# A change to a kernel

A Trainium2 kernel in raw Bass for eight cores. Each change is traced through the code before it is run; then its result is given, and at the end why.

## The inputs

From the reference program:

~~~python
kernel_name = 'mk_sandwich_d1_jaxref_1024_7beb0c'
def setup_inputs(seed: int = 0):
    np.random.seed(seed)
    _w = jnp.asarray
    def _L0_attn_setup():
        import jax, jax.numpy as jnp
        import numpy as np
        NUM_HEADS = 16
        HEAD_DIM = 64
        DIM = NUM_HEADS * HEAD_DIM
        SCALE = HEAD_DIM ** (-0.25)
        key = jax.random.key(seed)
        ks = jax.random.split(key, 6)
        B, L = (2, 2048)
        s = DIM ** (-0.5)
        return {'x': jax.random.normal(ks[0], (B, L, DIM), dtype=jnp.float32), 'Wq': jax.random.normal(ks[1], (DIM, DIM), dtype=jnp.float32) * s, 'Wk': jax.random.normal(ks[2], (DIM, DIM), dtype=jnp.float32) * s, 'Wv': jax.random.normal(ks[3], (DIM, DIM), dtype=jnp.float32) * s, 'Wo': jax.random.normal(ks[4], (DIM, DIM), dtype=jnp.float32) * s, 'bo': jnp.zeros((DIM,), dtype=jnp.float32)}
    _L0_attn_in = _L0_attn_setup()
    def _L0_ffn_setup():
        import jax, jax.numpy as jnp
        import numpy as np
        D_IN, D_HID = (1024, 4096)
        def _ternary(key, shape):
            return jax.random.randint(key, shape, -1, 2).astype(jnp.float32)
        def _tlin(x, w, s):
            return jnp.einsum('bsi,oi->bso', x, w) * s
        key = jax.random.key(seed)
        ks = jax.random.split(key, 12)
        inv = lambda fan: 1.0 / np.sqrt(fan).astype(np.float32)
        return {'x': jax.random.normal(ks[0], (4, 2048, D_IN), dtype=jnp.float32), 'w1_w': _ternary(ks[1], (D_HID, D_IN)), 'w1_s': jax.random.uniform(ks[2], (D_HID,), dtype=jnp.float32) * inv(D_IN), 'w2_w': _ternary(ks[3], (D_HID, D_IN)), 'w2_s': jax.random.uniform(ks[4], (D_HID,), dtype=jnp.float32) * inv(D_IN), 'h1_w': _ternary(ks[5], (D_HID, D_HID)), 'h1_s': jax.random.uniform(ks[6], (D_HID,), dtype=jnp.float32) * inv(D_HID), 'h2_w': _ternary(ks[7], (D_HID, D_HID)), 'h2_s': jax.random.uniform(ks[8], (D_HID,), dtype=jnp.float32) * inv(D_HID), 'w3_w': _ternary(ks[9], (D_IN, D_HID)), 'w3_s': jax.random.uniform(ks[10], (D_IN,), dtype=jnp.float32) * inv(D_HID)}
    _L0_ffn_in = _L0_ffn_setup()
    _d = {
        "L0_attn_x": _L0_attn_in["x"],
        "L0_attn_Wq": _L0_attn_in["Wq"],
        "L0_attn_Wk": _L0_attn_in["Wk"],
        "L0_attn_Wv": _L0_attn_in["Wv"],
        "L0_attn_Wo": _L0_attn_in["Wo"],
        "L0_attn_bo": _L0_attn_in["bo"],
        "L0_ffn_w1_w": _L0_ffn_in["w1_w"],
        "L0_ffn_w1_s": _L0_ffn_in["w1_s"],
        "L0_ffn_w2_w": _L0_ffn_in["w2_w"],
        "L0_ffn_w2_s": _L0_ffn_in["w2_s"],
        "L0_ffn_h1_w": _L0_ffn_in["h1_w"],
        "L0_ffn_h1_s": _L0_ffn_in["h1_s"],
        "L0_ffn_h2_w": _L0_ffn_in["h2_w"],
        "L0_ffn_h2_s": _L0_ffn_in["h2_s"],
        "L0_ffn_w3_w": _L0_ffn_in["w3_w"],
        "L0_ffn_w3_s": _L0_ffn_in["w3_s"],
    }
    _x0 = _d["L0_attn_x"]
    _d["L0_attn_x"] = jax.random.normal(jax.random.fold_in(jax.random.key(seed), 1), (8, 4096, 1024), dtype=_x0.dtype)
    del _x0
    return _d
~~~

## The kernel

This version passes the check below. Parts that the changes do not touch are left out, as marked.

~~~python
import contextlib
import numpy as np
import concourse.bass as bass
import concourse.mybir as mybir
from concourse.bass_utils import run_bass_kernel_spmd
F32 = mybir.dt.float32
BF16 = mybir.dt.bfloat16
I32 = mybir.dt.int32
AF = mybir.ActivationFunctionType
ALU = mybir.AluOpType
EPS = 1e-5
T, D, HID, NHP = 4096, 1024, 4096, 8
DC = D // 128
HC = HID // 128
NU = T // 128
NB = T // 512
NP = NB * NHP
BPP = 16
NK = NP * BPP
NSLOT = 5
def make_order():
    base = []
    def group(key, n):
        base.append(("mm", key, n))
    def point(*what):
        base.append(("at",) + what)
    for u in range(4):
        base.append(("T", u))
    for g in range(NB):
        todo = [("K", 0, g)] + [("V", 0, 4 * g + i) for i in range(4)]
        if g == 0:
            todo.append(("Q", 0, 0))
        for i, key in enumerate(todo):
            group(key, DC)
            if g + 1 < NB and i < 4:
                base.append(("T", 4 * (g + 1) + i))
    late = [("Q", hp, g) for g in (2, 3, 4, 5) for hp in range(NHP)]
    early = [("Q", hp, g) for g in (1, 6, 7) for hp in range(NHP)]
    for key in [("K", 1, g) for g in range(6)]:
        group(key, DC)
    for hp in range(NHP):
        point("pair", hp)
        todo = []
        if hp < NHP - 1:
            todo += [("K", hp + 1, g) for g in range(0 if hp else 6, NB)] + [("Q", hp + 1, 0)]
        if hp < 3:
            todo += [("V", 1, c) for c in range(11 * hp, min(11 * hp + 11, NU))]
        else:
            n = 2 if hp < NHP - 1 else 16
            todo += early[2 * (hp - 3):2 * (hp - 3) + n]
        for key in todo:
            group(key, DC)
    for key in late[:8]:
        group(key, DC)
    late = late[8:]
    for b in range(NB + 1):
        def between(i):
            if b:
                group(("W", b - 1, i // 4, i % 4), HC)
            else:
                for key in late[3 * i:3 * i + 3]:
                    group(key, DC)
        if b < NB:
            point("z", b)
            for oh in range(2):
                for t in range(4):
                    group(("Z", b, oh, t), NHP)
            point("zst", b, 0)
            for i in range(8):
                between(i)
                if i in (2, 3, 4, 5):
                    group(("X", b, i - 2), 1)
                if i < 3:
                    point("zst", b, i + 1)
                if i < 4:
                    point("res", b, i)
                if 1 <= i < 5:
                    point("ln2", b, i - 1)
        else:
            for i in range(8):
                between(i)
            break
        if b:
            point("ln3", b - 1)
        for s in range(HC // 4 + 1):
            if s < HC // 4:
                for i in range(4):
                    group(("U", b, 4 * s + i), DC)
            if s:
                for i in range(4):
                    group(("G", b, 4 * s - 4 + i), DC)
                if b and s <= 4:
                    point("fin", b - 1, s - 1)
        for s in range(2):
            for oc in range(HC):
                group(("H", b, s, oc), HC)
    point("ln3", NB - 1)
    for t in range(4):
        point("fin", NB - 1, t)
    z_at, h_at, pair_at, p = {}, {}, [], 0
    for it in base:
        if it[0] == "mm":
            if it[1][0] == "H" and it[1][2:] == (0, 0):
                h_at[it[1][1]] = p
            p += it[2]
        elif it[:2] == ("at", "z"):
            z_at[it[2]] = p
        elif it[:2] == ("at", "pair"):
            pair_at.append(p)
    fall = []
    lead = 12
    for b in range(NB):
        gap = 16 if b else 10
        end = z_at[b] - lead * gap - 16
        if b == 0:
            to = [pair_at[0]] + [p + 3 * DC for p in pair_at[1:]] + [end]
            for hp in range(NHP):
                fall += [to[hp] + i * (to[hp + 1] - to[hp]) // BPP for i in range(BPP)]
        else:
            n = NHP * BPP - lead
            fall += [h_at[b - 1] + i * (end - h_at[b - 1]) // n for i in range(n)]
        fall += [end + i * gap for i in range(lead)]
    order, p, k = [], 0, 0
    due, after = [], []
    def bursts():
        nonlocal k
        while k < len(fall) and fall[k] <= p:
            order.append(("B", k))
            for a in after:
                order.append(("at", "scale", a))
            after.clear()
            if k >= BPP and k % BPP == 3:
                due.append(k // BPP - 1)
            k += 1
    for it in base:
# ... lines 136 to 143 left out
        for j in range(it[2]):
            n = len(order)
            if k < len(fall) and fall[k] <= p:
                if j > lo:
                    order.append(("mm", it[1], lo, j))
# ... lines 149 to 151 left out
        order.append(("mm", it[1], lo, it[2]))
    assert k == len(fall) and not due and not after
    return order
GROUP_LEN = {"K": DC, "Q": DC, "V": DC, "Z": NHP, "X": 1, "N": 1, "U": DC, "G": DC,
             "H": HC, "W": HC}
def build_program():
    ORDER = make_order()
    FX, EVN, kq, KQ = {}, {}, 0, {}
    n_act = n_dve = 0
    for it in ORDER:
        if it[0] == "mm" and it[3] == GROUP_LEN[it[1][0]]:
            key = it[1]
            FX[key] = len(FX)
            if key[0] in "KQVN":
                n_act += 1
                EVN[key] = n_act
                if key[0] in "KQ":
                    KQ[key] = kq
                    kq += 1
            else:
                n_dve += 1
                EVN[key] = n_dve
    BY_FX = {i: key for key, i in FX.items()}
    WB = {}
# ... lines 176 to 180 left out
    USES = {}
    SLABS = []
    def slab_of(key, j):
        kind = key[0]
        if kind == "Z":
            return key[1], "wo", key[2]
        if kind == "U":
            return key[1], "w1", key[2] // 4
        if kind == "G":
            return key[1], "w2", key[2] // 4
        if kind == "H":
            return key[1], ("h1", "h2")[key[2]], key[3]
        return key[1], "w3", key[2] * 4 + j // 8
    for it in ORDER:
        if it[0] == "mm" and it[1][0] in "ZUGHW":
            for j in range(it[2], it[3]):
                use = slab_of(it[1], j)
                if use not in USES:
                    USES[use] = len(SLABS)
                    SLABS.append(None)
                SLABS[USES[use]] = (use[1:], it[1], j)
    FIRST = {}
# ... lines 203 to 206 left out
    def keep_block(what):
        return WB[what] % 3 if what[0] not in ("wo", "w3") else 0
    def from_input(n):
        return SLABS[n][1][1] <= keep_block(SLABS[n][0])
    def kept(n):
        return SLABS[n][1][1] == keep_block(SLABS[n][0])
    def n_kept(n):
        return sum(kept(i) for i in range(n % NSLOT, n + 1, NSLOT))
    nc = bass.Bass("TRN2", target_bir_lowering=False)
    x_h = nc.dram_tensor("x", [T, D], F32, kind="ExternalInput").ap()
    wk_h = nc.dram_tensor("Wk", [128, NHP * D], F32, kind="ExternalInput").ap()
    wq_h = nc.dram_tensor("Wq", [128, NHP * D], F32, kind="ExternalInput").ap()
    wv_h = nc.dram_tensor("Wv", [2, 128, DC * 512], F32, kind="ExternalInput").ap()
    bo_h = nc.dram_tensor("bo", [D], F32, kind="ExternalInput").ap()
    w_h = {"wo": nc.dram_tensor("Wo", [2, 128, 4096], F32, kind="ExternalInput").ap()}
    for nm, n in (("w1", HC // 4), ("w2", HC // 4), ("h1", HC), ("h2", HC), ("w3", 8)):
        w_h[nm] = nc.dram_tensor(nm + "w", [n, 128, 4096], F32, kind="ExternalInput").ap()
    scl_h = {nm: nc.dram_tensor(nm + "s", [128, HC], F32, kind="ExternalInput").ap()
             for nm in ("w1", "w2", "h1", "h2")}
    w3s_h = nc.dram_tensor("w3s", [D], F32, kind="ExternalInput").ap()
    out_h = nc.dram_tensor("out", [T, D], F32, kind="ExternalOutput").ap()
    k_s = nc.dram_tensor("k_s", [NHP, 128, T], BF16, kind="Internal").ap()
    q_s = nc.dram_tensor("q_s", [NHP, 128, T], BF16, kind="Internal").ap()
    v_s = nc.dram_tensor("v_s", [NHP, 128, T], BF16, kind="Internal").ap()
    y_s = nc.dram_tensor("y_s", [T, D], F32, kind="Internal").ap()
    wb_s = nc.dram_tensor("wb_s", [len(WB), 128, 4096], BF16, kind="Internal").ap()
    with contextlib.ExitStack() as top:
        top.enter_context(nc.allow_low_precision(reason="bf16 matmul operand staging"))
        base = (nc.sbuf_base + 31) // 32 * 32
        top.enter_context(nc.sbuf_tensor("arena", [128, 207 * 512], BF16))
        def at(name, cols, dt, kb):
            return nc.alloc_sbuf_tensor_at(name, [128, cols], dt, offset=base + int(kb * 1024))
        def sem(name):
            return top.enter_context(nc.semaphore(name))
# ... lines 241 to 244 left out
        acc = at("acc", 1024, F32, 46)
        hi, lo = at("hi", 1024, BF16, 50), at("lo", 1024, BF16, 52)
        oS, rs = at("oS", 512, F32, 54), at("rs", 512, F32, 56)
        oT = at("oT", NHP * 512, BF16, 58)
        lnT = at("lnT", DC * 512, BF16, 66)
        HBa = at("HBa", HC * 512, BF16, 74)
        HBb = at("HBb", HC * 512, BF16, 106)
        ftm = at("ftm", 4 * D, F32, 106)
        zb = [at(f"zb{t}", D, F32, 122 + 4 * t) for t in range(4)]
        tmpg = [at(f"tmpg{i}", 2048, F32, 122 + 8 * i) for i in range(2)]
        slab = [at(f"slab{i}", 4096, BF16, 138 + 8 * i) for i in range(NSLOT)]
        stmp = [at(f"stmp{i}", 2048, BF16, 178 + 4 * i) for i in range(2)]
        htmp = [at(f"htmp{i}", 1024, F32, 178 + 4 * i) for i in range(2)]
        xy = [at(f"xy{i}", D, F32, 186 + 4 * i) for i in range(2)]
        bo_sb, s3b = at("bo_sb", D, F32, 194), at("s3b", D, F32, 198)
        lnT1 = [at(f"lnT1_{g}", DC * 512, BF16, 74 + 8 * g) for g in range(NB)]
        wk, wq = at("wk", NHP * D, BF16, 138), at("wq", NHP * D, BF16, 162)
        wv = at("wv", DC * 512, BF16, 154)
        xr = [at(f"xr{i}", D, F32, 4 * i) for i in range(8)]
        l2tm = [at("l2tm0", D, BF16, 178), at("l2tm1", D, BF16, 180)]
        kst = [at(f"kst{i}", 512, BF16, 182 + i) for i in range(4)]
        vst = [at("vst0", 2048, BF16, 66), at("vst1", 2048, BF16, 70)]
        scl = {nm: at(f"scl_{nm}", HC, F32, 202 + i / 8)
               for i, nm in enumerate(("w1", "w2", "h1", "h2"))}
        ident = at("ident", 128, BF16, 202.5)
        ones = at("ones", 64, BF16, 202.75)
        iden_i = at("iden_i", 128, I32, 203)
        cst = at("cst", 8, F32, 203.5)
        bst1 = at("bst1", 12, F32, 204)
        bstz = at("bstz", 12, F32, 204 + 1 / 16)
        bst2 = at("bst2", 12, F32, 204 + 2 / 16)
        bst3 = at("bst3", 12, F32, 204 + 3 / 16)
        mv1 = at("mv1", 8, F32, 204 + 4 / 16)
        rs1 = at("rs1", 8, F32, 204 + 5 / 16)
        mvz = at("mvz", 8, F32, 204 + 6 / 16)
# ... lines 280 to 284 left out
        PS = top.enter_context(nc.psum_tensor("PS", [128, 8 * 512], F32))
        def bank(i):
            return PS[:, i * 512:(i + 1) * 512]
        def bank16(i):
            return bank(i).bitcast(BF16)
        def gbank(key):
            return 6 + FX[key] % 2
        iota_done, consts_done = sem("iota_done"), sem("consts_done")
        x_ld = [sem(f"x_ld{i}") for i in range(8)]
        s1_st, s1_v, s1_a, s1_r, ln1_n = (sem("s1_st"), sem("s1_v"), sem("s1_a"), sem("s1_r"),
                                          sem("ln1_n"))
        t1_tr, t1_ev = sem("t1_tr"), sem("t1_ev")
        wk_ld = [sem("wk_ld0"), sem("wk_ld")]
        wq_ld = [sem("wq_ld0"), sem("wq_ld")]
        wv_ld = sem("wv_ld")
        slab_st = [sem(f"slab_st{i}") for i in range(NSLOT)]
        slab_ld = [sem(f"slab_ld{i}") for i in range(NSLOT)]
        g_mm, a_ev, d_ev, w_free = sem("g_mm"), sem("a_ev"), sem("d_ev"), sem("w_free")
        kst_st = [sem(f"kst_st{i}") for i in range(4)]
        vst_st = [sem(f"vst_st{i}") for i in range(2)]
        kv_ld = [sem(f"kv_ld{i}") for i in range(2)]
        s_mm, p_exp, p_sum, o_done, os_ev = (sem("s_mm"), sem("p_exp"), sem("p_sum"),
                                             sem("o_done"), sem("os_ev"))
        os_c = sem("os_c")
        hi_ev, lo_ev, rs_r, o_norm = sem("hi_ev"), sem("lo_ev"), sem("rs_r"), sem("o_norm")
        xy_ld = [sem(f"xy_ld{i}") for i in range(2)]
        xy_use = sem("xy_use")
        c_ld = sem("c_ld")
        z_st, z_v, z_a, z_r, z_n = (sem("z_st"), sem("z_v"), sem("z_a"), sem("z_r"), sem("z_n"))
        l2_st, l2_v, l2_a, l2_r, l2_n = (sem("l2_st"), sem("l2_v"), sem("l2_a"), sem("l2_r"),
                                         sem("l2_n"))
        l3_st, l3_v, l3_a, l3_r, l3_n = (sem("l3_st"), sem("l3_v"), sem("l3_a"), sem("l3_r"),
                                         sem("l3_n"))
        y_st = [sem(f"y_st{t}") for t in range(4)]
        silu_ev, gelu_ev, out_st = sem("silu_ev"), sem("gelu_ev"), sem("out_st")
        def drained(key):
            return (a_ev if key[0] in "KQVN" else d_ev), EVN[key]
        def done(key):
            return g_mm, FX[key] + 1
        def ends(it):
            return it[0] == "mm" and it[3] == GROUP_LEN[it[1][0]]
        def released(n):
            what, key, j = SLABS[n]
            if key[0] == "W" and j % 32 != 31:
                return w_free, key[1] * 6 + key[2] * 3 + j // 8 + 1
            return done(key)
        def x_use(b, t):
            return 8 * b - 4 + t if b else t
        def f_use(b, t):
            return (8 * b + 8 if b < NB - 1 else 8 * NB - 4) + t
        def sync_prog(e):
            for nm in ("w1", "w2", "h1", "h2"):
                e.dma_start(scl[nm][:, :], scl_h[nm]).then_inc(c_ld, 16)
            for u in range(8):
                e.dma_start(xr[u][:, :], x_h[u * 128:(u + 1) * 128, :]).then_inc(x_ld[u], 16)
            def load_pair(i):
                b, hp = divmod(i, NHP)
                if b == 0:
                    for r in range(2):
                        e.wait_ge(vst_st[r], 16 * 4 * (hp // 4 + 1))
                last = max(KQ["Q", hp, b], KQ["K", hp, NB - 1])
                for r in range(4):
                    e.wait_ge(kst_st[r], 16 * len(range(r, last + 1, 4)))
                if i >= 2:
                    e.wait_ge(o_done, i - 1)
                e.dma_start(kT[i % 2][:, :], k_s[hp]).then_inc(kv_ld[i % 2], 16)
                e.dma_start(qT[i % 2][:, :], q_s[hp][:, b * 512:(b + 1) * 512]) \
                    .then_inc(kv_ld[i % 2], 16)
                e.dma_start(vt[i % 2][:, :], v_s[hp]).then_inc(kv_ld[i % 2], 16)
            def load_x(b, t):
                m = x_use(b, t)
                u = 4 * b + t
                if m >= 2:
                    e.wait_ge(xy_use, m - 1)
                e.dma_start(xy[m % 2][:, :], x_h[u * 128:(u + 1) * 128, :]) \
                    .then_inc(xy_ld[m % 2], 16)
            def load_y(b, t):
                m = f_use(b, t)
                u = 4 * b + t
                e.wait_ge(y_st[t], 16 * (b + 1))
                e.wait_ge(xy_use, m - 1)
                e.dma_start(xy[m % 2][:, :], y_s[u * 128:(u + 1) * 128, :]) \
                    .then_inc(xy_ld[m % 2], 16)
            for it in ORDER:
                if it[0] == "T":
                    u = it[1] + 8
                    if u < NU:
                        e.wait_ge(ln1_n, u - 7)
                        e.dma_start(xr[u % 8][:, :], x_h[u * 128:(u + 1) * 128, :]) \
                            .then_inc(x_ld[u % 8], 16)
                    if u == NU + 7:
                        e.dma_start(bo_sb[:, :], bo_h[None, :].to_broadcast([128, D])) \
                            .then_inc(c_ld, 16)
                        e.dma_start(s3b[:, :], w3s_h[None, :].to_broadcast([128, D])) \
                            .then_inc(c_ld, 16)
                elif it[0] == "B":
                    i, s = divmod(it[1], BPP)
                    if i + 1 < NP and s == (11 if i + 1 < NHP else 1):
                        load_pair(i + 1)
                elif it[0] == "mm":
                    key = it[1]
                    if key[0] in "ZUGHW":
                        for j in range(it[2], it[3]):
                            n = USES[slab_of(key, j)]
                            if FIRST[n] == (key, j) and kept(n):
                                e.wait_ge(slab_ld[n % NSLOT], 16 * (n // NSLOT + 1))
                                e.dma_start(wb_s[WB[SLABS[n][0]]], slab[n % NSLOT][:, :]) \
                                    .then_inc(slab_st[n % NSLOT], 16)
                    if not ends(it):
                        continue
                    if key[0] in "KQ":
                        dst = (k_s if key[0] == "K" else q_s)[key[1]]
                        r = KQ[key] % 4
                        e.wait_ge(*drained(key))
                        e.dma_start(dst[:, key[2] * 512:(key[2] + 1) * 512], kst[r][:, :]) \
                            .then_inc(kst_st[r], 16)
                        if key == ("K", 1, 0):
                            load_pair(0)
                    elif key[0] == "V" and key[2] % 4 == 3:
                        half, c = key[1:]
                        e.wait_ge(*drained(key))
                        e.dma_start(
                            v_s[4 * half:4 * half + 4].rearrange("n p c -> p n c")
                            [:, :, (c - 3) * 128:(c + 1) * 128],
                            vst[c // 4 % 2][:, :].rearrange("p (n c) -> p n c", n=4)) \
                            .then_inc(vst_st[c // 4 % 2], 16)
                    elif key[0] == "Z" and key[2:] == (0, 0):
                        load_x(key[1], 0)
                        load_x(key[1], 1)
                    elif key[0] == "W" and key[2:] == (1, 1):
                        load_y(key[1], 0)
                        load_y(key[1], 1)
                elif it[:2] == ("at", "res"):
                    b, t = it[2:]
                    u = 4 * b + t
                    e.wait_ge(xy_use, x_use(b, t) + 1)
                    e.dma_start(y_s[u * 128:(u + 1) * 128, :], zb[t][:, :]).then_inc(y_st[t], 16)
                    if t < 2:
                        load_x(b, t + 2)
                elif it[:2] == ("at", "fin"):
                    b, t = it[2:]
                    u = 4 * b + t
                    e.wait_ge(xy_use, f_use(b, t) + 1)
                    e.dma_start(out_h[u * 128:(u + 1) * 128, :], ftm[:, t * D:(t + 1) * D]) \
                        .then_inc(out_st, 16)
                    if t < 2:
                        load_y(b, t + 2)
            e.wait_ge(out_st, 16 * NU)
        def gpsimd_prog(e):
            e.iota(iden_i[:, :], [[1, 128]], base=0, channel_multiplier=-1) \
                .then_inc(iota_done, 1)
            e.wait_ge(iota_done, 1)
            e.tensor_single_scalar(ident[:, :], iden_i[:, :], 0, ALU.is_equal) \
                .then_inc(consts_done, 1)
            e.memset(ones[:, :], 1.0).then_inc(consts_done, 1)
            e.memset(cst[:, 0:1], EPS).then_inc(consts_done, 1)
            e.dma_start(wk[:, 0:2 * D], wk_h[:, 0:2 * D]).then_inc(wk_ld[0], 16)
            e.dma_start(wv[:, :], wv_h[0]).then_inc(wv_ld, 16)
            e.dma_start(wq[:, 0:D], wq_h[:, 0:D]).then_inc(wq_ld[0], 16)
            e.wait_ge(ln1_n, NU - 6)
            e.dma_start(wk[:, 2 * D:], wk_h[:, 2 * D:]).then_inc(wk_ld[1], 16)
            e.dma_start(wq[:, D:], wq_h[:, D:]).then_inc(wq_ld[1], 16)
            e.wait_ge(*done(("V", 0, NU - 1)))
            e.dma_start(wv[:, :], wv_h[1]).then_inc(wv_ld, 16)
            for n in range(len(SLABS)):
                if n >= NSLOT:
                    e.wait_ge(*released(n - NSLOT))
                    if kept(n - NSLOT):
                        e.wait_ge(slab_st[n % NSLOT], 16 * n_kept(n - NSLOT))
                elif n < 2:
                    e.wait_ge(*done(("K", NHP - 1, NB - 1)))
                elif n == 2:
                    e.wait_ge(*done(("V", 1, NU - 1)))
                else:
                    e.wait_ge(*done(("Q", NHP - 1, 5)))
                what = SLABS[n][0]
                src = w_h[what[0]][what[1]] if from_input(n) else wb_s[WB[what]]
                e.dma_start(slab[n % NSLOT][:, :], src).then_inc(slab_ld[n % NSLOT], 16)
        def tensor_prog(e):
            def weights(key, j):
                n = USES[slab_of(key, j)]
                e.wait_ge(slab_ld[n % NSLOT], 16 * (n // NSLOT + 1))
                return slab[n % NSLOT]
            def group_mm(key, j):
                kind, i = key[0], FX[key]
                out = bank(6 + i % 2)
                last = GROUP_LEN[kind] - 1
                if j == 0 and i >= 2:
                    e.wait_ge(*drained(BY_FX[i - 2]))
                if kind in "KQ":
                    hp, g = key[1:]
                    if j == 0:
                        e.wait_ge(t1_ev, 4 * (g + 1))
                        e.wait_ge((wk_ld if kind == "K" else wq_ld)[hp >= (2 if kind == "K" else 1)],
                                  16)
                    w = wk if kind == "K" else wq
                    lhsT = w[:, hp * D + j * 128:hp * D + (j + 1) * 128]
                    rhs = lnT1[g][:, j * 512:(j + 1) * 512]
                elif kind == "V":
                    half, c = key[1:]
                    if j == 0:
                        e.wait_ge(t1_ev, 4 * (c // 4) + 4)
                        e.wait_ge(wv_ld, 16 * (half + 1))
                    o = j * 512 + c % 4 * 128
                    lhsT = lnT1[c // 4][:, o:o + 128]
                    rhs = wv[:, j * 512:(j + 1) * 512]
                elif kind == "Z":
                    b, oh, t = key[1:]
                    if j == 0 and oh == 0 and t == 0:
                        e.wait_ge(o_norm, NHP * (b + 1))
                    w = weights(key, j) if j == 0 else slab[USES[slab_of(key, j)] % NSLOT]
                    lhsT = oT[:, j * 512 + t * 128:j * 512 + t * 128 + 128]
                    rhs = w[:, j * 512:(j + 1) * 512]
                elif kind in "UG":
                    b, oc = key[1:]
                    if kind == "U" and j == 0 and oc == 0:
                        e.wait_ge(*drained(("X", b, 3)))
                    w = weights(key, j) if j == 0 else slab[USES[slab_of(key, j)] % NSLOT]
                    o = (oc % 4 * DC + j) * 128
                    lhsT, rhs = w[:, o:o + 128], lnT[:, j * 512:(j + 1) * 512]
                elif kind == "H":
                    b, s, oc = key[1:]
                    if oc == 0:
                        if s == 0:
                            e.wait_ge(*drained(("G", b, j)))
                        elif j % 2 == 0:
                            e.wait_ge(gelu_ev, HC * b + j // 2 + 1)
                    w = weights(key, j) if j == 0 else slab[USES[slab_of(key, j)] % NSLOT]
                    src = (HBa, HBb)[s]
                    lhsT, rhs = w[:, j * 128:(j + 1) * 128], src[:, j * 512:(j + 1) * 512]
                elif kind == "W":
                    b, half, t = key[1:]
                    if j == 0 and half == 0 and t == 0:
                        e.wait_ge(gelu_ev, HC * (b + 1))
                    w = weights(key, j) if j % 8 == 0 else slab[USES[slab_of(key, j)] % NSLOT]
                    lhsT = HBa[:, j * 512 + t * 128:j * 512 + t * 128 + 128]
                    rhs = w[:, j % 8 * 512:j % 8 * 512 + 512]
                elif kind == "X":
                    b, t = key[1:]
                    e.wait_ge(l2_n, 4 * b + t + 1)
                    for c in range(DC):
                        tr = e.transpose(bank16(6 + i % 2)[:, c * 128:(c + 1) * 128],
                                         l2tm[t % 2][:, c * 128:(c + 1) * 128], ident[:, :])
                    tr.then_inc(g_mm, 1)
                    return
                else:
                    e.wait_ge(lo_ev, key[1] + 1)
                    for part in range(2):
# ... lines 533 to 543 left out
            def burst(k):
# ... lines 545 to 548 left out
                if k < NK:
                    i, s = divmod(k, BPP)
                    if s == 0:
                        e.wait_ge(kv_ld[i % 2], 48 * (i // 2 + 1))
                    for c in range(2):
                        for m in range(2):
                            for h in range(2):
                                o = (2 * s + c) * 128 + 64 * m
                                mm = e.matmul(
                                    bank(2 * c + h)[64 * m:64 * m + 64, :],
                                    kT[i % 2][64 * h:64 * h + 64, o:o + 64],
                                    qT[i % 2][64 * h:64 * h + 64, :], start=True, stop=True)
                    mm.then_inc(s_mm, 1)
                if k:
                    i, s = divmod(k - 1, BPP)
                    if s == 0 and i:
                        e.wait_ge(os_ev, i)
                    for c in range(2):
                        for h in range(2):
                            for r in range(2):
                                o = (2 * s + c) * 128 + 64 * h
                                mm = e.matmul(
                                    bank(4 + r)[64 * h:64 * h + 64, :],
                                    vt[i % 2][64 * r:64 * r + 64, o:o + 64],
                                    pt[(k - 1) % 3][64 * r:64 * r + 64,
                                                    c * 1024 + h * 512:c * 1024 + h * 512 + 512],
                                    start=(s == 0 and c == 0), stop=(s == BPP - 1 and c == 1))
                    if s == BPP - 1:
                        mm.then_inc(o_done, 1)
            e.wait_ge(consts_done, 3)
            for it in ORDER:
                if it[0] == "T":
                    u = it[1]
                    e.wait_ge(ln1_n, u + 1)
                    if u >= 2:
                        e.wait_ge(t1_ev, u - 1)
                    for j in range(DC):
                        tr = e.transpose(bank16(u % 2)[:, j * 128:(j + 1) * 128],
                                         l2tm[u % 2][:, j * 128:(j + 1) * 128], ident[:, :])
# ... lines 588 to 593 left out
        def scalar_prog(e):
            def rstd(var, tmp, dst, a_sem, a_val, r_sem):
                e.activation(tmp, var, AF.Ln, bias=cst[:, 0:1]).then_inc(a_sem, 1)
                e.wait_ge(a_sem, a_val)
                e.activation(dst, tmp, AF.Exp, scale=-0.5).then_inc(r_sem, 1)
            def rstd_1(u):
                k = u % 4
                e.wait_ge(s1_v, u + 1)
                if u >= 4:
                    e.wait_ge(ln1_n, u - 3)
                rstd(mv1[:, 2 * k + 1:2 * k + 2], rs1[:, 2 * k:2 * k + 1],
                     rs1[:, 2 * k + 1:2 * k + 2], s1_a, u + 1, s1_r)
            def rstd_z(b, t):
                m = 4 * b + t
                e.wait_ge(z_v, m + 1)
                if b:
                    e.wait_ge(z_n, m - 3)
                rstd(mvz[:, 2 * t + 1:2 * t + 2], rsz[:, 2 * t:2 * t + 1],
                     rsz[:, 2 * t + 1:2 * t + 2], z_a, m + 1, z_r)
            def rstd_2(b, t):
                m = 4 * b + t
                e.wait_ge(l2_v, m + 1)
                if b:
                    e.wait_ge(l2_n, m - 3)
                rstd(mv2[:, 2 * t + 1:2 * t + 2], rs2[:, 2 * t:2 * t + 1],
                     rs2[:, 2 * t + 1:2 * t + 2], l2_a, m + 1, l2_r)
            def rstd_3(b):
                e.wait_ge(l3_v, 4 * (b + 1))
                if b:
                    e.wait_ge(l3_n, 4 * b)
                rstd(mv3[:, :].rearrange("p (t k) -> p t k", k=2)[:, :, 1], rs3[:, 0:4],
                     rs3[:, 4:8], l3_a, b + 1, l3_r)
            def silu(b, s):
                m = b * (HC // 4) + s
                e.wait_ge(*drained(("U", b, 4 * s + 3)))
                if s >= 2:
                    e.wait_ge(*drained(("G", b, 4 * s - 5)))
                if b == 0 and s == 1:
                    for r in range(4):
                        e.wait_ge(kst_st[r], 16 * len(range(r, len(KQ), 4)))
                e.activation(stmp[s % 2][:, :], tmpg[s % 2][:, :], AF.Silu).then_inc(silu_ev, 1)
            def gelu(b, s, oc):
                dst = (HBb, HBa)[s]
                e.wait_ge(*drained(("H", b, s, oc)))
                if s == 0 and oc == 1 and b:
                    e.wait_ge(out_st, 16 * 4 * b)
                if s == 1 and oc == 1:
                    e.wait_ge(*done(("H", b, 0, HC - 1)))
                e.activation(dst[:, (oc - 1) * 512:(oc + 1) * 512], htmp[oc // 2 % 2][:, :],
                             AF.Gelu).then_inc(gelu_ev, 1)
            e.wait_ge(consts_done, 3)
            rstd_1(0)
            rstd_1(1)
            late = None
            n_b = sum(1 for it in ORDER if it[0] == "B")
            for it in ORDER:
                if it[0] == "T":
                    u = it[1]
                    if u + 2 < NU:
                        rstd_1(u + 2)
                    e.wait_ge(t1_tr, u + 1)
# ... lines 655 to 658 left out
                elif it[0] == "B":
                    k = it[1]
                    if k < NK:
                        e.wait_ge(s_mm, k + 1)
                        if k >= 3:
                            e.wait_ge(p_sum, 2 * (k - 2))
                        e.activation(pt[k % 3][:, :], PS[:, 0:2048], AF.Exp,
                                     scale=0.125).then_inc(p_exp, 1)
                    if late:
                        gelu(*late)
                        late = None
                    n_b -= 1
                elif ends(it):
                    key = it[1]
                    if key[0] in "KQ":
                        m = KQ[key]
                        e.wait_ge(*done(key))
                        if m >= 4:
                            e.wait_ge(kst_st[m % 4], 16 * (m // 4))
                        e.copy(kst[m % 4][:, :], bank(gbank(key))).then_inc(a_ev, 1)
                    elif key[0] == "V":
                        half, c = key[1:]
                        m = half * 8 + c // 4
                        e.wait_ge(*done(key))
                        if m >= 2 and c % 4 == 0:
                            e.wait_ge(vst_st[m % 2], 16 * (m // 2))
# ... lines 685 to 690 left out
                    elif key[0] == "H" and key[3] % 2:
                        if late:
                            gelu(*late)
                        late = key[1:]
                        if n_b == 0 or key[3] == HC - 1:
                            gelu(*late)
                            late = None
                    elif key[0] == "N":
                        i = key[1]
                        e.wait_ge(*done(key))
                        if i:
                            e.wait_ge(o_norm, i)
# ... lines 703 to 711 left out
        def vector_prog(e):
            def stats(bst, src, mv, st_sem, n, v_sem):
                for k in range(2):
                    e.bn_stats(bst[:, 6 * k:6 * k + 6], src[:, k * 512:(k + 1) * 512]) \
                        .then_inc(st_sem, 1)
                e.wait_ge(st_sem, 2 * n + 2)
                e.bn_aggr(mv, bst[:, :].rearrange("p (k c) -> p k c", c=6)).then_inc(v_sem, 1)
            def normalize(dst, src, mean, rstd, done):
                e.tensor_scalar(dst, src, mean, rstd, ALU.subtract, ALU.mult).then_inc(done, 1)
            def stats_1(u):
                k = u % 4
                e.wait_ge(x_ld[u % 8], 16 * (u // 8 + 1))
                if u >= 4:
                    e.wait_ge(ln1_n, u - 3)
                if u:
                    e.wait_ge(s1_v, u)
                stats(bst1, xr[u % 8], mv1[:, 2 * k:2 * k + 2], s1_st, u, s1_v)
            def norm_1(u):
                k = u % 4
                e.wait_ge(s1_r, u + 1)
                if u >= 2:
                    e.wait_ge(t1_tr, u - 1)
                normalize(l2tm[u % 2][:, :], xr[u % 8][:, :], mv1[:, 2 * k:2 * k + 1],
                          rs1[:, 2 * k + 1:2 * k + 2], ln1_n)
            def sums(k, c):
                p = pt[k % 3]
                if k % BPP == 0:
                    if c == 0:
                        e.wait_ge(p_exp, k + 1)
                        if k:
                            e.wait_ge(lo_ev, k // BPP)
                        e.tensor_add(acc[:, :], p[:, 0:1024], p[:, 1024:2048]).then_inc(p_sum, 2)
                else:
                    e.wait_ge(p_exp, k + 1)
                    e.wait_ge(p_sum, 2 * k + c)
                    e.tensor_add(acc[:, :], acc[:, :], p[:, c * 1024:(c + 1) * 1024]) \
                        .then_inc(p_sum, 1)
            def o_out(i):
                e.wait_ge(o_done, i + 1)
                if i:
                    e.wait_ge(o_norm, i)
                e.tensor_copy(oS[:, :], bank(4)).then_inc(os_c, 1)
                e.wait_ge(os_c, i + 1)
                e.tensor_add(oS[:, :], oS[:, :], bank(5)).then_inc(os_ev, 1)
            def sum_hi(i):
                e.wait_ge(p_sum, 2 * BPP * (i + 1))
                if i:
                    e.wait_ge(*done(("N", i - 1)))
                e.tensor_copy(hi[:, :], acc[:, :]).then_inc(hi_ev, 1)
            def sum_lo(i):
                e.wait_ge(hi_ev, i + 1)
                e.tensor_sub(lo[:, :], acc[:, :], hi[:, :]).then_inc(lo_ev, 1)
            def drain(key):
                kind = key[0]
                src = bank(gbank(key))
                e.wait_ge(*done(key))
                if kind == "U":
                    b, oc = key[1:]
                    s = oc // 4
                    if oc % 4 == 0:
                        if s >= 2:
                            e.wait_ge(silu_ev, b * (HC // 4) + s - 1)
                        else:
                            for t in (2 * s, 2 * s + 1):
                                e.wait_ge(y_st[t], 16 * (b + 1))
                                e.wait_ge(l2_n, 4 * b + t + 1)
                    e.tensor_scalar(tmpg[s % 2][:, oc % 4 * 512:oc % 4 * 512 + 512], src,
                                    scl["w1"][:, oc:oc + 1], None, ALU.mult).then_inc(d_ev, 1)
                elif kind == "G":
                    b, oc = key[1:]
                    s = oc // 4
                    e.wait_ge(silu_ev, b * (HC // 4) + s + 1)
                    e.scalar_tensor_tensor(
                        HBa[:, oc * 512:(oc + 1) * 512], src, scl["w2"][:, oc:oc + 1],
                        stmp[s % 2][:, oc % 4 * 512:oc % 4 * 512 + 512],
                        ALU.mult, ALU.mult).then_inc(d_ev, 1)
                elif kind == "H":
                    b, s, oc = key[1:]
                    n = HC * b + s * (HC // 2) + oc // 2
                    if oc % 2 == 0:
                        if s or oc >= 4:
                            e.wait_ge(gelu_ev, n - 1)
                        elif oc < 4:
                            e.wait_ge(*drained(("G", b, HC - 1)))
                    e.tensor_scalar(htmp[oc // 2 % 2][:, oc % 2 * 512:oc % 2 * 512 + 512], src,
                                    scl[("h1", "h2")[s]][:, oc:oc + 1], None, ALU.mult) \
                        .then_inc(d_ev, 1)
                elif kind == "Z":
                    b, oh, t = key[1:]
                    e.tensor_add(zb[t][:, oh * 512:oh * 512 + 512], src,
                                 bo_sb[:, oh * 512:oh * 512 + 512]).then_inc(d_ev, 1)
                elif kind == "X":
                    b, t = key[1:]
                    dst = lnT[:, :].rearrange("p (j c) -> p j c", c=512) \
                        [:, :, t * 128:(t + 1) * 128]
                    e.tensor_copy(dst, bank16(gbank(key)).rearrange("p (j c) -> p j c", c=128)) \
                        .then_inc(d_ev, 1)
                elif kind == "W":
                    b, half, t = key[1:]
                    m = 4 * b + t
                    f = ftm[:, t * D:(t + 1) * D]
                    e.tensor_mul(f[:, half * 512:half * 512 + 512], src,
                                 s3b[:, half * 512:half * 512 + 512]).then_inc(d_ev, 1)
                    if half:
                        e.wait_ge(*drained(key))
                        if m:
                            e.wait_ge(l3_v, m)
# ... lines 819 to 821 left out
            def stats_z(b, t):
                m = 4 * b + t
                e.wait_ge(*drained(("Z", b, 1, t)))
                if m:
                    e.wait_ge(z_v, m)
                if b:
                    e.wait_ge(z_n, m - 3)
                stats(bstz, zb[t], mvz[:, 2 * t:2 * t + 2], z_st, m, z_v)
# ... lines 830 to 844 left out
            def norm_2(b, t):
                m = 4 * b + t
                e.wait_ge(l2_r, m + 1)
                if t >= 2:
                    e.wait_ge(*done(("X", b, t - 2)))
                normalize(l2tm[t % 2][:, :], zb[t][:, :], mv2[:, 2 * t:2 * t + 1],
                          rs2[:, 2 * t + 1:2 * t + 2], l2_n)
            def finish(b, t):
                m = 4 * b + t
                n = f_use(b, t)
                f = ftm[:, t * D:(t + 1) * D]
                e.wait_ge(l3_r, b + 1)
                normalize(f, f, mv3[:, 2 * t:2 * t + 1], rs3[:, 4 + t:5 + t], l3_n)
                e.wait_ge(l3_n, m + 1)
                e.wait_ge(xy_ld[n % 2], 16 * (n // 2 + 1))
                e.tensor_add(f, f, xy[n % 2][:, :]).then_inc(xy_use, 1)
            stats_1(0)
            stats_1(1)
            for u in range(NU):
                norm_1(u)
                if u + 2 < NU:
                    stats_1(u + 2)
            e.wait_ge(c_ld, 16 * 6)
            rest = None
            for it in ORDER:
                if it[0] == "B":
                    k = it[1]
                    if rest is not None:
                        sums(rest, 1)
                        rest = None
                    if k > NK + 1 or k == 0:
                        continue
                    i, s = divmod(k, BPP)
                    if s == 0:
                        o_out(i - 1)
                        sums(k - 1, 0)
                        sums(k - 1, 1)
                        sum_hi(i - 1)
                    else:
                        if s == 1 and i:
                            sum_lo(i - 1)
# ... lines 886 to 888 left out
                elif ends(it):
                    if it[1][0] not in "KQVN":
                        drain(it[1])
                    if rest is not None:
                        sums(rest, 1)
                        rest = None
                elif it[:2] == ("at", "scale"):
                    i = it[2]
                    b, hp = divmod(i, NHP)
                    e.wait_ge(rs_r, i + 1)
                    if b:
                        e.wait_ge(*done(("Z", b - 1, 1, 3)))
                    e.tensor_mul(oT[:, hp * 512:(hp + 1) * 512], oS[:, :],
                                 rs[:, :]).then_inc(o_norm, 1)
                elif it[:2] == ("at", "zst"):
# ... lines 904 to 918 left out
def _get_program():
    if not _prog_cache:
        _prog_cache[0] = build_program()
    return _prog_cache[0]
def kernel(**inputs):
    x = np.ascontiguousarray(np.asarray(inputs["L0_attn_x"], dtype=np.float32))
    B = x.shape[0]
    assert x.shape[1:] == (T, D)
    nc = _get_program()
    def arr(k):
        return np.ascontiguousarray(np.asarray(inputs[k], dtype=np.float32))
    def slabs(k, per):
        w = arr(k)
        No, Ni = w.shape
        w = w.reshape(No // (128 * per), per, 128, Ni // 128, 128)
        return np.ascontiguousarray(w.transpose(0, 4, 1, 3, 2)).reshape(
            No // (128 * per), 128, per * Ni)
    def cols(k):
        return np.ascontiguousarray(arr(k).reshape(-1, 128).T)
    def by_cols(k, width):
        w = arr(k).reshape(D // 128, 128, D // width, width)
        return w.transpose(2, 1, 0, 3)
    def by_pair(k):
        return np.ascontiguousarray(by_cols(k, 128).transpose(1, 0, 2, 3)).reshape(128, -1)
    def halves(k):
        return np.ascontiguousarray(by_cols(k, 512)).reshape(2, 128, -1)
# ... lines 945 to 959 left out
~~~

## The check

Each version is built for the chip and then run in the instruction-level simulator with its race detector on. The run must end, and the outputs must be finite and agree with the reference within bounds. A version can fail by a data race, a semaphore race, a deadlock, NaN or inf, wrong values, a read of memory that it has not written, or a refusal by the build. The simulator fills memory that was never written with NaN and refuses most reads of bytes that still belong to an earlier tile.

## Change 1, to the kernel above

~~~diff
--- before.py
+++ after.py
@@ -34,25 +34,28 @@
             group(key, DC)
             if g + 1 < NB and i < 4:
                 base.append(("T", 4 * (g + 1) + i))
-    late = [("Q", hp, g) for g in (2, 3, 4, 5) for hp in range(NHP)]
-    early = [("Q", hp, g) for g in (1, 6, 7) for hp in range(NHP)]
-    for key in [("K", 1, g) for g in range(6)]:
+    for key in [("K", 1, g) for g in range(NB)]:
         group(key, DC)
-    for hp in range(NHP):
-        point("pair", hp)
-        todo = []
-        if hp < NHP - 1:
-            todo += [("K", hp + 1, g) for g in range(0 if hp else 6, NB)] + [("Q", hp + 1, 0)]
-        if hp < 3:
-            todo += [("V", 1, c) for c in range(11 * hp, min(11 * hp + 11, NU))]
-        else:
-            n = 2 if hp < NHP - 1 else 16
-            todo += early[2 * (hp - 3):2 * (hp - 3) + n]
+    point("pair", 0)
+    v = [("V", 1, c) for c in range(NU)]
+    for hp in range(1, NHP):
+        if hp == 5:
+            point("pair", 1)
+        todo = [("Q", hp, 0)]
+        if hp > 1:
+            todo += [("K", hp, g) for g in range(NB)]
+        todo += v[:11] if hp > 1 else []
+        v = v[11:] if hp > 1 else v
         for key in todo:
             group(key, DC)
-    for key in late[:8]:
+    n_late = 39
+    late = [("Q", hp, g) for g in range(1, NB) for hp in range(NHP)]
+    for key in late[:-n_late]:
         group(key, DC)
-    late = late[8:]
+    late = late[-n_late:]
+    for key in late[:15]:
+        group(key, DC)
+    late = late[15:]
     for b in range(NB + 1):
         def between(i):
             if b:
@@ -113,9 +116,10 @@
         gap = 16 if b else 10
         end = z_at[b] - lead * gap - 16
         if b == 0:
-            to = [pair_at[0]] + [p + 3 * DC for p in pair_at[1:]] + [end]
-            for hp in range(NHP):
-                fall += [to[hp] + i * (to[hp + 1] - to[hp]) // BPP for i in range(BPP)]
+            n = 3 * BPP + 8
+            fall += [pair_at[0] + i * (pair_at[1] - pair_at[0]) // n for i in range(n)]
+            m = NHP * BPP - n
+            fall += [pair_at[1] + i * (end - pair_at[1]) // m for i in range(m)]
         else:
             n = NHP * BPP - lead
             fall += [h_at[b - 1] + i * (end - h_at[b - 1]) // n for i in range(n)]
@@ -259,7 +263,7 @@
         bo_sb, s3b = at("bo_sb", D, F32, 194), at("s3b", D, F32, 198)
         lnT1 = [at(f"lnT1_{g}", DC * 512, BF16, 74 + 8 * g) for g in range(NB)]
         wk, wq = at("wk", NHP * D, BF16, 138), at("wq", NHP * D, BF16, 162)
-        wv = at("wv", DC * 512, BF16, 154)
+        wv = [at("wv0", DC * 512, BF16, 154), at("wv1", DC * 512, BF16, 186)]
         xr = [at(f"xr{i}", D, F32, 4 * i) for i in range(8)]
         l2tm = [at("l2tm0", D, BF16, 178), at("l2tm1", D, BF16, 180)]
         kst = [at(f"kst{i}", 512, BF16, 182 + i) for i in range(4)]
@@ -309,7 +313,7 @@
         hi_ev, lo_ev, rs_r, o_norm = sem("hi_ev"), sem("lo_ev"), sem("rs_r"), sem("o_norm")
         xy_ld = [sem(f"xy_ld{i}") for i in range(2)]
         xy_use = sem("xy_use")
-        c_ld = sem("c_ld")
+        c_ld, b_ld = sem("c_ld"), sem("b_ld")
         z_st, z_v, z_a, z_r, z_n = (sem("z_st"), sem("z_v"), sem("z_a"), sem("z_r"), sem("z_n"))
         l2_st, l2_v, l2_a, l2_r, l2_n = (sem("l2_st"), sem("l2_v"), sem("l2_a"), sem("l2_r"),
                                          sem("l2_n"))
@@ -372,14 +376,9 @@
                         e.wait_ge(ln1_n, u - 7)
                         e.dma_start(xr[u % 8][:, :], x_h[u * 128:(u + 1) * 128, :]) \
                             .then_inc(x_ld[u % 8], 16)
-                    if u == NU + 7:
-                        e.dma_start(bo_sb[:, :], bo_h[None, :].to_broadcast([128, D])) \
-                            .then_inc(c_ld, 16)
-                        e.dma_start(s3b[:, :], w3s_h[None, :].to_broadcast([128, D])) \
-                            .then_inc(c_ld, 16)
                 elif it[0] == "B":
                     i, s = divmod(it[1], BPP)
-                    if i + 1 < NP and s == (11 if i + 1 < NHP else 1):
+                    if i + 1 < NP and s == (10 if i + 1 < NHP else 1):
                         load_pair(i + 1)
                 elif it[0] == "mm":
                     key = it[1]
@@ -409,6 +408,8 @@
                             vst[c // 4 % 2][:, :].rearrange("p (n c) -> p n c", n=4)) \
                             .then_inc(vst_st[c // 4 % 2], 16)
                     elif key[0] == "Z" and key[2:] == (0, 0):
+                        if key[1] == 0:
+                            e.wait_ge(*done(("V", 1, NU - 1)))
                         load_x(key[1], 0)
                         load_x(key[1], 1)
                     elif key[0] == "W" and key[2:] == (1, 1):
@@ -439,13 +440,15 @@
             e.memset(ones[:, :], 1.0).then_inc(consts_done, 1)
             e.memset(cst[:, 0:1], EPS).then_inc(consts_done, 1)
             e.dma_start(wk[:, 0:2 * D], wk_h[:, 0:2 * D]).then_inc(wk_ld[0], 16)
-            e.dma_start(wv[:, :], wv_h[0]).then_inc(wv_ld, 16)
+            e.dma_start(wv[0][:, :], wv_h[0]).then_inc(wv_ld, 16)
             e.dma_start(wq[:, 0:D], wq_h[:, 0:D]).then_inc(wq_ld[0], 16)
             e.wait_ge(ln1_n, NU - 6)
+            e.dma_start(wv[1][:, :], wv_h[1]).then_inc(wv_ld, 16)
             e.dma_start(wk[:, 2 * D:], wk_h[:, 2 * D:]).then_inc(wk_ld[1], 16)
             e.dma_start(wq[:, D:], wq_h[:, D:]).then_inc(wq_ld[1], 16)
-            e.wait_ge(*done(("V", 0, NU - 1)))
-            e.dma_start(wv[:, :], wv_h[1]).then_inc(wv_ld, 16)
+            e.wait_ge(s_mm, 1)
+            e.dma_start(bo_sb[:, :], bo_h[None, :].to_broadcast([128, D])).then_inc(b_ld, 16)
+            e.dma_start(s3b[:, :], w3s_h[None, :].to_broadcast([128, D])).then_inc(b_ld, 16)
             for n in range(len(SLABS)):
                 if n >= NSLOT:
                     e.wait_ge(*released(n - NSLOT))
@@ -456,7 +459,7 @@
                 elif n == 2:
                     e.wait_ge(*done(("V", 1, NU - 1)))
                 else:
-                    e.wait_ge(*done(("Q", NHP - 1, 5)))
+                    e.wait_ge(*done(("Q", NHP - 1, NB - 1)))
                 what = SLABS[n][0]
                 src = w_h[what[0]][what[1]] if from_input(n) else wb_s[WB[what]]
                 e.dma_start(slab[n % NSLOT][:, :], src).then_inc(slab_ld[n % NSLOT], 16)
@@ -487,7 +490,7 @@
                         e.wait_ge(wv_ld, 16 * (half + 1))
                     o = j * 512 + c % 4 * 128
                     lhsT = lnT1[c // 4][:, o:o + 128]
-                    rhs = wv[:, j * 512:(j + 1) * 512]
+                    rhs = wv[half][:, j * 512:(j + 1) * 512]
                 elif kind == "Z":
                     b, oh, t = key[1:]
                     if j == 0 and oh == 0 and t == 0:
@@ -798,6 +801,8 @@
                         .then_inc(d_ev, 1)
                 elif kind == "Z":
                     b, oh, t = key[1:]
+                    if (b, oh, t) == (0, 0, 0):
+                        e.wait_ge(b_ld, 16 * 2)
                     e.tensor_add(zb[t][:, oh * 512:oh * 512 + 512], src,
                                  bo_sb[:, oh * 512:oh * 512 + 512]).then_inc(d_ev, 1)
                 elif kind == "X":
@@ -864,7 +869,7 @@
                 norm_1(u)
                 if u + 2 < NU:
                     stats_1(u + 2)
-            e.wait_ge(c_ld, 16 * 6)
+            e.wait_ge(c_ld, 16 * 4)
             rest = None
             for it in ORDER:
                 if it[0] == "B":
~~~

### Trace

**Step 1, the diff in order.**
- `make_order`: all eight K(1,g) come before `point("pair", 0)`; `pair` is marked only twice. All Q(hp,g≥1) become one list sorted by g, with 39 held back, 15 of those placed before Z(0) and 24 left for `between`.
- `fall`, b = 0: 56 bursts up to `pair_at[1]`, then 72 up to `end`.
- `wv` becomes two buffers, at 154 and at 186 KiB.
- New semaphore `b_ld`; the `bo_sb` and `s3b` loads move from the sync queue to gpsimd, after `s_mm` ≥ 1.
- `load_pair` moves from s == 11 to s == 10.
- `load_x` of block 0 waits for V(1,31).
- gpsimd loads `wv[1]` after `ln1_n` ≥ 26. Slabs 3 and 4 wait for Q(7,7).
- The V rhs is `wv[half]`. The Z(0,0,0) drain waits `b_ld` ≥ 32. `c_ld` falls to 64.

**Step 2, burst count.** Block 0 gives 56 + 72 + 12 = 140, as 8·16 + 12 did. Each later block gives 116 + 12, so the total of 1036 is unchanged. The positions rise. Lines 136 to 143, which place the N groups, are left out.

**Step 3, can `load_pair` block the sync queue?** It waits for stores that the same queue must already have issued.
- From `pair` 0 to `pair` 1 there are 1 + 20 + 20 + 19 = 60 groups, or 480 matmuls.
- Pair 1 loads at B 10, position 85; Q(1,0) ends at 8.
- Pair 2 loads at B 26, position 222; its nine groups end at 80.
- Pair 3 loads at B 42, position 360; its groups end at 240.
- Pair 4 loads at B 58, position 480 + 9, and needs V(1,31), which ends at 480. It clears.
- After `pair` 1 there are 27 + 17 + 15 = 59 groups, 472 matmuls, so `end` is 336 further on and the step is 336/72.
- Pairs 5, 6 and 7 load at 84, 158 and 233, and need 72, 144 and 216.
- Pair 8 loads at B 113, position 266; Q(0,1) ends at 224.

No deadlock here.

**Step 4, `wv_ld` with two loads.** Can the load of `wv[1]` help meet the half-0 wait of 16? gpsimd issues it after `e.wait_ge(ln1_n, NU - 6)`, that is 26. `norm_1(25)` waits `t1_tr` ≥ 24, so transposes to u = 23 are done. On the tensor queue V(0,0), which waits `wv_ld` ≥ 16, stands before T 23. The first load has therefore landed before the second is issued. The half-1 wait of 32 needs both.

**Step 5, bytes 186 to 194.** `wv[1]` shares them with `xy[0]` and `xy[1]`. `load_x(0,0)` is the first `xy` write and is preceded by `e.wait_ge(*done(("V", 1, NU - 1)))`. V(1,31) is the last V, so that line closes it.

**Step 6, constants.** `c_ld` now counts the four `scl` loads, 64. `b_ld` counts two, 32. The first `bo_sb` read is the Z(0,0,0) drain, behind the wait. The vector engine reads `s3b` later, in W. gpsimd's `s_mm` wait precedes the slab loads, and burst 0 needs no slab. These are sound.

**Step 7, slabs.** K(7,7), V(1,31) and Q(7,7) are the last readers of `wk`, `wv[0]` and `wq`. Slabs 0 and 1 serve Z; 2, 3 and 4 are first needed by U and G, after all of `between`. Waiting for Q(7,7) creates no cycle.

**Step 8, what do the moved Q groups read?** They use `rhs = lnT1[g][:, j * 512:(j + 1) * 512]`. The list has 56 keys with g outermost. The first 17 and then 15 are placed before `point("z", 0)`. Indices 32 to 55 remain, and 1 + 32//8 = 5, so the 24 left for `between(0)` to `between(7)` are g = 5, 6 and 7.

The addresses are `lnT1_{g}` at 74 + 8g, 8 KiB each: g = 6 is 122 to 130 and g = 7 is 130 to 138. `zb{t}` is at 122 + 4t, 4 KiB each. So `zb[0]` and `zb[1]` cover `lnT1[6]`, while `zb[2]` and `zb[3]` cover `lnT1[7]`.

Before the change, `early` held g = 1, 6 and 7 and was exhausted at hp = 7, before Z(0). `late` held only g = 2 to 5, at 90 to 122, outside `zb`.

**Step 9, which comes first, the overwrite or the read?** The Z drain writes `e.tensor_add(zb[t][:, oh * 512:oh * 512 + 512], src, ...)` for all eight Z(0) groups. Q(0,5) waits for the drain two groups back, Z(0,1,2) unless an N group intervenes, and the next for Z(0,1,3). Q(0,6) is the ninth key in `between`, at i = 2. By then every byte of `lnT1[6]` and `lnT1[7]` has been replaced by fp32 Z results, on every schedule. All sixteen groups Q(0..7,6) and Q(0..7,7) read the wrong data.

**Step 10, is it also a race?** The Z writes are ordered before those reads by the `drained` waits. The later in-place work on `zb` is in left-out lines (830 to 844, and the scalar engine's 703 to 711). Before Q(0,6) stand `res` 0, `res` 1 and `ln2` 0. If the scalar engine runs `rstd_2(0,0)` and `rstd_2(0,1)` at `res` 0 and `res` 1, their `l2_v` waits follow those vector writes, and its later copy of Q(6,5) releases Q(0,6). For g = 7, at i = 5, `res` 2 and 3 lie earlier still. The reads therefore look ordered after the writes, though this depends on unseen lines, so a race remains possible.

**Step 11, what value results?** Each fp32 word of `zb` is read as two bf16 elements. The low half holds mantissa bits that behave as random, so its 8-bit exponent field takes any value, and about 1 in 256 is all ones: NaN or inf. Thousands of such words feed each matmul, so NaN reaches nearly every Q column of g = 6 and 7. It passes through `kst` to `q_s`, then through the scores and Exp of blocks 6 and 7 into `out`.

**Step 12, weighing.** Queue order, semaphores and the new buffers hold. The certain fault is that `lnT1[6]` and `lnT1[7]` are overwritten by `zb` before their last sixteen Q groups. Fp32 bytes taken as bf16 should give NaN or inf before any comparison of values. A reported race on `zb` is the second possibility.

Verdict before the run: it produces NaN or inf (chance of passing: 4 in 100).

### Result

The version read memory that it had not written, or went out of bounds.

~~~text
RuntimeError: Attempt to read data for sbuf tensor lnT1_6_87 (id: 51) accessed memory that's potentially conflicting with
  - zb0_62 (line 242, 
~~~

## Trying a fix

Steps 8 and 9 found this fault. The cut message names `lnT1_6` as the tensor read and `zb0` as the conflicting one: both start at 122 KiB. The address clash is refused before step 11's NaN arises. The repair must also move the slab wait to the new last Q group.

~~~diff
--- before.py
+++ after.py
@@ -50,5 +50,5 @@
             group(key, DC)
     n_late = 39
-    late = [("Q", hp, g) for g in range(1, NB) for hp in range(NHP)]
+    late = [("Q", hp, g) for g in (1, 6, 7, 2, 3, 4, 5) for hp in range(NHP)]
     for key in late[:-n_late]:
         group(key, DC)
@@ -460,5 +460,5 @@
                     e.wait_ge(*done(("V", 1, NU - 1)))
                 else:
-                    e.wait_ge(*done(("Q", NHP - 1, NB - 1)))
+                    e.wait_ge(*done(("Q", NHP - 1, 5)))
                 what = SLABS[n][0]
                 src = w_h[what[0]][what[1]] if from_input(n) else wb_s[WB[what]]
~~~

The 32 keys before Z(0) become g = 1, 6, 7 and 2; the 24 after it have g = 3, 4 and 5, at 98 to 122 KiB, below `zb`. Q(7,5) is now the last reader of `wq`, so slabs 3 and 4 stay guarded. Counts and burst positions are unchanged, and Q(0,1) still precedes pair 8's load. The remaining risk is a fault in left-out lines or the new burst spacing that the first failure hid. Chance of passing: 88 in 100.

The patched version passed the check.

The patched version passed, which confirms that no Q group reads `zb` bytes any more and bears out the forecast. It was not run on a chip. The patch cures the fault. It gives up only the ascending order of g, and no other printed place needs mending. The slab wait was not tested alone, so its need rests on the addresses of `wq` and slabs 3 and 4.

## Why change 1 failed

The rule follows from the buffer addresses: each read of `lnT1[6]` or `lnT1[7]` must precede the first Z(0) drain that overwrites its bytes, through `zb[0]` and `zb[1]` for g = 6, and `zb[2]` and `zb[3]` for g = 7. In the earlier kernel the list `early`, holding g = 1, 6 and 7, did that. A chip would be harmed, since the overwrite is certain and Q for g = 6 and 7 would be computed from fp32 bytes of `zb` (not run).

The trace in hindsight. The cause and the failure were foreseen, but not the first symptom. Steps 8 and 9 decided it.

Step 12 is false where it says "should give NaN or inf before any comparison of values" as the first event: the simulator refused the read itself, so step 11's NaN was never reached (not run). Step 7 is false where it makes V(1,31) the last reader of `wv[0]`: with `rhs = wv[half]` that group reads `wv[1]`, and `wv[0]` is last read by V(0,31), which comes earlier, so the wait before slab 2 is still long enough. Step 11 is false where NaN reaches "nearly every Q column": an element's place in its fp32 word follows the parity of its column, so only about half the columns take the low halves, which still would put NaN in `out` (not run). Recounted and right: 60 groups and 480 matmuls, 59 and 472, 336/72, 1036 bursts, and the `load_pair` positions.

Step 10 rested on left-out lines. The message reports no race, and the patched version has no g = 6 or 7 read after Z(0), so that doubt falls away there.

To carry over. When work groups are moved past a point where a buffer's bytes are reused, list which indices land after it and compare their addresses in KiB with the new tenant's. Here, a read of overlaid bytes was refused by the simulator before any value was judged.
